# A change to a kernel

A Trainium2 kernel in raw Bass. Each change is traced through the code before it is run; then its result is given, and at the end why.

## The inputs

From the reference program:

~~~python
kernel_name = 'mk_xattn_ffn_d1_seqx_r8_cd3f0d'
~~~

The reference program's inputs, by name, type and shape:

~~~text
x: float32 [4, 256, 256]
itok_BxS_13_99985: int32 [4, 256]
ctx_2048: float32 [4, 256, 256]
L0_ffn_router_weight: float32 [16, 256]
L0_ffn_e_bias: float32 [16]
L0_ffn_w_up: float32 [16, 256, 128]
L0_ffn_w_down: float32 [16, 128, 256]
L0_ffn_shared_up: float32 [256, 512]
L0_ffn_shared_down: float32 [512, 256]
~~~

## The kernel

This version passes the check below.

~~~python
import concourse.bass as bass
from concourse import mybir
from contextlib import ExitStack
F32, F32R, BF16, I32 = mybir.dt.float32, mybir.dt.float32r, mybir.dt.bfloat16, mybir.dt.int32
ALU, ACT = mybir.AluOpType, mybir.ActivationFunctionType
AXX = mybir.AxisListType.X
P = 128
TOKENS, D = 1024, 256
KB = D // P
NT = TOKENS // P
CHUNKS, CT = 2, 4
CW = CT * P
E1, F1, VOCAB = 4, 256, 12500
PER_EXPERT = VOCAB // E1
E2, F2, K2 = 16, 128, 2
GROUPS, GE = 4, 4
SH = 512
SB = SH // P
EPS = 1e-5
OUT_PARTS = [(0, 1), (1, 3), (3, 5), (5, 7), (7, 8)]
X_PARTS = [(0, CT), (CT, NT)]
ROW = D + 2
SLOT_TILES = (K2 * TOKENS - E2) // P + E2
OUT_OF_BOUNDS = 4096
CONSTS = 18
NXS = 4
STEPS = CHUNKS * E1
NBLK = 2 * STEPS
NG = 8
FIRST = 5
UNROLL = 2 * NXS
MAIN = 3
AFTER = FIRST + MAIN * UNROLL
def build(nc, x, token_ids, ctx_w, router_w, e_bias, w_up, w_down, shared_up, shared_down, out):
    ctx = ExitStack()
    with ctx:
        def sb(name, shape, dt=F32):
            return ctx.enter_context(nc.sbuf_tensor(name, shape, dt))
        def sem(name):
            return ctx.enter_context(nc.semaphore(name))
        slots = nc.dram_tensor("slots", [SLOT_TILES * P, ROW], F32, kind="Internal").ap()
        routed = nc.dram_tensor("routed", [K2 * TOKENS, D], F32, kind="Internal").ap()
        X = sb("X", [P, NT, D])
        rows = sb("rows", [P, NT * K2 * ROW])
        rows_v = rows[:, :].rearrange("p (t k r) -> p t k r", t=NT, k=K2)
        back = rows[:, 0:NT * K2 * D].rearrange("p (t r) -> p t r", t=NT)
        XThi = sb("XThi", [P, KB, TOKENS], F32R)
        XTlo = sb("XTlo", [P, KB, TOKENS], F32R)
        ctx_raw = sb("ctx_raw", [P, E1 * KB, D])
        WThi = sb("WThi", [P, E1, KB, F1], F32R)
        WTlo = sb("WTlo", [P, E1, KB, F1], F32R)
        rw_raw = sb("rw_raw", [P, D])
        RWhi = sb("RWhi", [P, KB, P], F32R)
        RWlo = sb("RWlo", [P, KB, P], F32R)
        bias = sb("bias", [P, E2])
        su_raw = sb("su_raw", [P, KB, SH])
        SUhi = sb("SUhi", [P, KB, SH], F32R)
        SUlo = sb("SUlo", [P, KB, SH], F32R)
        sd_raw = sb("sd_raw", [P, SB, D])
        SDhi = sb("SDhi", [P, SB, D], F32R)
        SDlo = sb("SDlo", [P, SB, D], F32R)
        WU = sb("WU", [P, E2 * KB * F2])
        WD = sb("WD", [P, E2 * D])
        ids = sb("ids", [NT, P], I32)
        tile_code = sb("tile_code", [NT, P], BF16)
        code = sb("code", [P, TOKENS], BF16)
        sg = sb("sg", [P, 4, CW])
        sq = sb("sq", [P, 4, CW])
        act1 = sb("act1", [P, 4, CW])
        Ghi = sb("Ghi", [P, NG, CW], F32R)
        Glo = sb("Glo", [P, NG, CW], F32R)
        yTs = sb("yTs", [P, KB, CW])
        logits_T = yTs[0:E2]
        stats = sb("stats", [P, NT, 6])
        mv = sb("mv", [P, NT, 2])
        rstd = sb("rstd", [P, NT])
        shift = sb("shift", [P, NT])
        var = sb("var", [P, NT])
        minus_half_var = sb("minus_half_var", [P, NT])
        half_way = sb("half_way", [P, NT])
        guess = sb("guess", [P, NT], I32)
        XS = sb("XS", [P, NXS, ROW])
        meta = sb("meta", [P, SLOT_TILES * 2], I32)
        XST = sb("XST", [P, 2, D])
        R = sb("R", [P, 2, P])
        AT = sb("AT", [P, 2, P])
        Y = ctx_raw[:, 0:NXS, :]
        WU_now = ctx_raw[:, NXS:NXS + 2, :]
        WD_now = ctx_raw[:, NXS + 2:NXS + 4, :]
        dest = sb("dest", [P, NXS], I32)
        ident = sb("ident", [P, P])
        ident_b = sb("ident_b", [NT, NT], BF16)
        before = sb("before", [P, P], BF16)
        ones = sb("ones", [P, P], BF16)
        lower_group = sb("lower_group", [P, GROUPS, GROUPS])
        expert_no = sb("expert_no", [P, E2])
        starts = sb("starts", [P, NT])
        tile_no = sb("tile_no", [1, 32])
        pad_row = sb("pad_row", [P, ROW])
        ones_f = sb("ones_f", [P, E2])
        SC = sb("SC", [P, NT, E2])
        biased = sb("biased", [P, NT, E2])
        pairs = sb("pairs", [P, NT * GROUPS, 6])
        gscore = sb("gscore", [P, NT, GROUPS])
        beats = sb("beats", [P, NT, GROUPS, GROUPS])
        ties = sb("ties", [P, NT, GROUPS, GROUPS])
        grank = sb("grank", [P, NT, GROUPS])
        masked = sb("masked", [P, NT, E2])
        top = sb("top", [P, NT, 8])
        top_i = sb("top_i", [P, NT, 8], mybir.dt.uint32)
        cand = sb("cand", [P, K2, NT, E2])
        hit = sb("hit", [P, K2, NT, E2])
        chosen = sb("chosen", [P, NT, E2], BF16)
        pv = sb("pv", [P, K2, NT])
        psum_w = sb("psum_w", [P, NT])
        over = sb("over", [P, E2, NT])
        tiles_of = sb("tiles_of", [P, E2])
        ends = sb("ends", [P, E2 + 1])
        first, tiles_to = ends[:, 0:E2], ends[:, 1:E2 + 1]
        picked = sb("picked", [P, K2, NT, E2])
        place = sb("place", [P, NT, E2])
        spot = sb("spot", [P, K2, NT])
        spot_i = sb("spot_i", [P, K2, NT], I32)
        past = yTs[0:1, 0, :].rearrange("p (n e) -> p n e", e=E2)
        texp = sb("texp", [1, 32])
        texp_i = sb("texp_i", [1, 32], I32)
        misc = [ctx.enter_context(nc.psum_tensor(f"misc{i}", [P, CW], F32)) for i in range(2)]
        H = [ctx.enter_context(nc.psum_tensor(f"H{i}", [P, CW], F32)) for i in range(4)]
        YT = [ctx.enter_context(nc.psum_tensor(f"YT{i}", [P, CW], F32)) for i in range(2)]
        SD_BANKS = [YT[0], YT[1], misc[0], misc[1]]
        W_BANKS = [H[2], H[3], YT[0], YT[1]]
        x_in = [sem(f"x_in{part}") for part in range(len(X_PARTS))]
        ids_in, ctx_in, rw_in, bias_in = sem("ids_in"), [sem(f"ctx_in{h}") for h in range(2)], sem("rw_in"), sem("bias_in")
        su_in, sd_in, wu_in, wd_in = sem("su_in"), sem("sd_in"), sem("wu_in"), sem("wd_in")
        pads_out = sem("pads_out")
        consts = sem("consts")
        dve_chain = sem("dve_chain")
        normed = [sem(f"normed{n}") for n in range(2 * CHUNKS)]
        moved = sem("moved")
        hi_done = sem("hi_done")
        misc_free = sem("misc_free")
        encoded = sem("encoded")
        codes_ready = sem("codes_ready")
        codes_saved = sem("codes_saved")
        w_moved = sem("w_moved")
        whi_done = sem("whi_done")
        wlo_done = sem("wlo_done")
        shi_done = sem("shi_done")
        slo_done = sem("slo_done")
        stats_ready = sem("stats_ready")
        copied = sem("copied")
        h_ready = sem("h_ready")
        sq_done = sem("sq_done")
        act_ready = sem("act_ready")
        ghi_done, glo_done = sem("ghi_done"), sem("glo_done")
        y_done = sem("y_done")
        yT_saved = sem("yT_saved")
        logits_ready = sem("logits_ready")
        logits_saved = sem("logits_saved")
        scored = sem("scored")
        chosen_ready = sem("chosen_ready")
        spots_ready = sem("spots_ready")
        weighed = sem("weighed")
        texp_ready = sem("texp_ready")
        sd_ready = sem("sd_ready")
        sd_added = sem("sd_added")
        rows_out = sem("rows_out")
        xs_in = [sem(f"xs_in{b}") for b in range(NXS)]
        y_out = [sem(f"y_out{b}") for b in range(NXS)]
        xt_ready, xt_saved = sem("xt_ready"), sem("xt_saved")
        up_picked, down_picked = sem("up_picked"), sem("down_picked")
        up_ready, r_ready, a_ready = sem("up_ready"), sem("r_ready"), sem("a_ready")
        down_ready, y_saved = sem("down_ready"), sem("y_saved")
        meta_ready, dest_ready = sem("meta_ready"), sem("dest_ready")
        scatters_begun = sem("scatters_begun")
        back_in = [sem(f"back_in{q}") for q in range(len(OUT_PARTS))]
        out_ready = sem("out_ready")
        out_done = sem("out_done")
        U_X = [[0, 1], [2, 3]]
        U_RW = 4
        U_BACK = [[5, 6], [7, 8]]
        U_X2 = [[9, 10], [11, 12]]
        U_LOGITS = 13
        U_RANK = 14
        SPLITS = [0, 1, 2, 3, 4, 9, 10, 11, 12]
        def bank_of(u):
            if u in U_X2[0]:
                return H[U_X2[0].index(u)]
            return YT[U_X2[1].index(u)] if u in U_X2[1] else misc[u % 2]
        x_t = x.rearrange("b (s p) d -> p (b s) d", p=P)
        out_t = out.rearrange("b (s p) d -> p (b s) d", p=P)
        routed_t = routed.rearrange("(t p k) d -> p t (k d)", p=P, k=K2)
        slots_t = slots.rearrange("(n p) r -> n p r", p=P)
        block = ctx.enter_context(nc.Block())
        @block.sync
        def _(sp):
            for part, (t0, t1) in enumerate(X_PARTS):
                sp.dma_start(X[:, t0:t1, :], x_t[:, t0:t1, :]).then_inc(x_in[part], 16)
            sp.dma_start(ids[:], token_ids.rearrange("b (s p) -> (b s) p", p=P)).then_inc(ids_in, 16)
            sp.dma_start(su_raw[:], shared_up.rearrange("(k p) n -> p k n", p=P)).then_inc(su_in, 16)
            sp.dma_start(sd_raw[:], shared_down.rearrange("(k p) n -> p k n", p=P)).then_inc(sd_in, 16)
            sp.dma_start(WU[:].rearrange("p (e k f) -> p e k f", e=E2, k=KB),
                         w_up.rearrange("e (k p) f -> p e k f", p=P)).then_inc(wu_in, 16)
            sp.dma_start(WD[:].rearrange("p (e d) -> p e d", e=E2),
                         w_down.rearrange("e p d -> p e d")).then_inc(wd_in, 16)
            sp.wait_ge(rows_out, 16 * K2 * NT)
            def load(n, rows_of, b):
                if not (isinstance(n, int) and n < NXS):
                    sp.wait_ge(xt_ready, n - NXS + 1)
                    sp.wait_ge(meta_ready, n - NXS + 1)
                sp.dma_start(XS[:, b, :], rows_of).then_inc(xs_in[b], 16)
            for n in range(NXS):
                load(n, slots_t[n], n)
            with sp.Fori(1, SLOT_TILES // NXS) as i:
                for b in range(NXS):
                    load(NXS * i + b, slots[bass.ds(NXS * P * i + b * P, P), :], b)
            for n in range(SLOT_TILES // NXS * NXS, SLOT_TILES):
                load(n, slots_t[n], n % NXS)
            for b in range(NXS):
                sp.wait_ge(y_out[b], 16 * ((SLOT_TILES - 1 - b) // NXS + 1))
            for q, (t0, t1) in enumerate(OUT_PARTS):
                sp.dma_start(back[:, t0:t1, :], routed_t[:, t0:t1, :]).then_inc(back_in[q], 16)
            for q, (t0, t1) in enumerate(OUT_PARTS):
                sp.wait_ge(out_ready, q + 1)
                sp.dma_start(out_t[:, t0:t1, :], X[:, t0:t1, :]).then_inc(out_done, 16)
            sp.wait_ge(out_done, 16 * len(OUT_PARTS))
            sp.wait_ge(pads_out, 16)
        @block.gpsimd
        def _(pool):
            n = [0]
            def const(ins):
                n[0] += 1
                ins.then_inc(consts, 1)
            const(pool.memset(rw_raw[:], 0.0))
            const(pool.memset(ends[:, 0:1], 0.0))
            const(pool.memset(ident[:], 0.0))
            const(pool.memset(ident_b[:], 0.0))
            const(pool.memset(before[:], 1.0))
            const(pool.memset(lower_group[:], 1.0))
            const(pool.memset(pad_row[:], 0.0))
            const(pool.memset(ones[:], 1.0))
            const(pool.memset(ones_f[:], 1.0))
            pool.wait_ge(consts, n[0])
            const(pool.affine_select(out=ident[:], in_=ident[:], compare_op=ALU.not_equal, fill=1.0, base=0,
                                     pattern=[[-1, P]], channel_multiplier=1))
            const(pool.affine_select(out=ident_b[:], in_=ident_b[:], compare_op=ALU.not_equal, fill=1.0, base=0,
                                     pattern=[[-1, NT]], channel_multiplier=1))
            const(pool.affine_select(out=before[:], in_=before[:], compare_op=ALU.is_gt, fill=0.0, base=0,
                                     pattern=[[1, P]], channel_multiplier=-1))
            const(pool.affine_select(out=lower_group[:], in_=lower_group[:], compare_op=ALU.is_gt, fill=0.0,
                                     base=0, pattern=[[1, GROUPS], [-1, GROUPS]], channel_multiplier=0))
            const(pool.memset(pad_row[:, D + 1:D + 2].bitcast(I32), OUT_OF_BOUNDS))
            const(pool.iota(expert_no[:], pattern=[[1, E2]], base=0, channel_multiplier=0,
                            allow_small_or_imprecise_dtypes=True))
            const(pool.iota(starts[:], pattern=[[P, NT]], base=0, channel_multiplier=0,
                            allow_small_or_imprecise_dtypes=True))
            const(pool.iota(tile_no[:], pattern=[[1, 32]], base=0, channel_multiplier=0,
                            allow_small_or_imprecise_dtypes=True))
            const(pool.iota(rows_v[:, :, :, D + 1:D + 2].bitcast(I32),
                            pattern=[[K2 * P, NT], [1, K2], [0, 1]], base=0, channel_multiplier=K2))
            assert n[0] == CONSTS
            for k, (raw, hi, lo, landed) in enumerate(((su_raw, SUhi, SUlo, su_in), (sd_raw, SDhi, SDlo, sd_in))):
                pool.wait_ge(landed, 16)
                pool.tensor_copy(hi[:], raw[:]).then_inc(shi_done, 1)
                pool.wait_ge(shi_done, k + 1)
                pool.tensor_tensor(lo[:], raw[:], hi[:].bitcast(F32), ALU.subtract).then_inc(slo_done, 1)
            pool.wait_ge(consts, CONSTS)
            pool.wait_ge(wu_in, 16)
            pool.wait_ge(wd_in, 16)
            pool.dma_start(slots.rearrange("(n p) r -> p n r", p=P),
                           pad_row[:].unsqueeze(1).broadcast_to([P, SLOT_TILES, ROW])).then_inc(pads_out, 16)
            for t in range(NT):
                pool.wait_ge(normed[CHUNKS + t // CT], CT)
                pool.tensor_copy(rows_v[:, t, 1, 0:D], rows_v[:, t, 0, 0:D]).then_inc(copied, 1)
            pool.wait_ge(pads_out, 16)
            pool.wait_ge(weighed, K2)
            pool.wait_ge(spots_ready, 1)
            pool.wait_ge(copied, NT)
            for t in range(NT):
                for k in range(K2):
                    pool.indirect_dma_start(
                        slots, bass.IndirectOffsetOnAxis(ap=spot_i[:, k, t:t + 1], axis=0),
                        rows_v[:, t, k, :], None, bounds_check=SLOT_TILES * P - 1,
                        oob_is_err=False).then_inc(rows_out, 16)
            def scatter(b, n):
                pool.wait_ge(y_saved, n + 1)
                pool.wait_ge(dest_ready, n + 1)
                pool.sem_inc(scatters_begun, 1)
                pool.indirect_dma_start(
                    routed, bass.IndirectOffsetOnAxis(ap=dest[:, b:b + 1], axis=0),
                    Y[:, b, :], None, bounds_check=K2 * TOKENS - 1, oob_is_err=False).then_inc(y_out[b], 16)
            with pool.Fori(0, SLOT_TILES // NXS) as i:
                for b in range(NXS):
                    scatter(b, NXS * i + b)
            for n_ in range(SLOT_TILES // NXS * NXS, SLOT_TILES):
                scatter(n_ % NXS, n_)
        @block.tensor
        def _(pe):
            def use(u):
                if u in U_X2[1]:
                    pe.wait_ge(yT_saved, 4 * CHUNKS)
                elif u in U_X2[0]:
                    pe.wait_ge(sq_done, NBLK)
                elif u >= 2:
                    before_it = u - 2 if u < U_LOGITS else u - 6
                    pe.wait_ge(misc_free, before_it + 1)
                return bank_of(u)
            def transpose_x(c, kb, u, call):
                bank = use(u)
                pe.wait_ge(normed[call], CT)
                for j in range(CT):
                    last = pe.transpose(bank[:, j * P:(j + 1) * P],
                                        rows_v[:, c * CT + j, 0, kb * P:(kb + 1) * P], ident[:])
                last.then_inc(moved, 1)
            def spread_codes(c):
                pe.wait_ge(wlo_done, c + 1)
                for j in range(CT):
                    t = c * CT + j
                    last = pe.matmul(H[2 + c][:, j * P:(j + 1) * P], ident_b[:, t:t + 1].broadcast_to([NT, P]),
                                     tile_code[:], start=True, stop=True)
                last.then_inc(codes_ready, 1)
            def transpose_w(e):
                for kb in range(KB):
                    for ib in range(KB):
                        last = pe.transpose(W_BANKS[e][:, kb * F1 + ib * P:kb * F1 + (ib + 1) * P],
                                            ctx_raw[:, e * KB + ib, kb * P:(kb + 1) * P], ident[:])
                last.then_inc(w_moved, 1)
            def split_product(dst, pairs_of, sg_check=False):
                terms = [t for (ahi, alo, bhi, blo) in pairs_of for t in ((ahi, bhi), (ahi, blo), (alo, bhi))]
                for j, (a, b) in enumerate(terms):
                    last = pe.matmul(dst, a, b, start=(j == 0), stop=(j == len(terms) - 1))
                return last
            def hidden(s):
                c, e = divmod(s, E1)
                if e == 0:
                    for kb in range(KB):
                        u = SPLITS.index(U_X[c][kb]) + 1
                        pe.wait_ge(hi_done, u)
                        pe.wait_ge(misc_free, U_X[c][kb] + 1)
                pe.wait_ge(whi_done, e + 1)
                pe.wait_ge(wlo_done, e + 1)
                for b in range(2):
                    n = 2 * s + b
                    if n >= 4:
                        pe.wait_ge(sq_done, n - 3)
                    elif n >= 2:
                        pe.wait_ge(codes_saved, n - 1)
                    w = slice(b * P, (b + 1) * P)
                    cw = slice(c * CW, (c + 1) * CW)
                    split_product(H[n % 4][:], [(WThi[:, e, kb, w], WTlo[:, e, kb, w],
                                                 XThi[:, kb, cw], XTlo[:, kb, cw]) for kb in range(KB)]
                                  ).then_inc(h_ready, 1)
            def project(s):
                c, e = divmod(s, E1)
                if e == 0:
                    if c:
                        pe.wait_ge(yT_saved, 4 * c)
                    else:
                        pe.wait_ge(wlo_done, E1)
                for b in range(2):
                    n = 2 * s + b
                    pe.wait_ge(ghi_done, n + 1)
                    pe.wait_ge(glo_done, n + 1)
                    for db in range(KB):
                        w = slice(db * P, (db + 1) * P)
                        g = n % NG
                        terms = ((WThi, Ghi), (WThi, Glo), (WTlo, Ghi))
                        for j, (a, gg) in enumerate(terms):
                            last = pe.matmul(YT[db][:], a[:, e, b, w], gg[:, g, :],
                                             start=(e == 0 and b == 0 and j == 0),
                                             stop=(e == E1 - 1 and b == 1 and j == 2))
                last.then_inc(y_done, 1)
            def transpose_back(c):
                for half in range(2):
                    bank = use(U_BACK[c][half])
                    pe.wait_ge(yT_saved, 4 * c + 2 * half + 2)
                    for j in range(2):
                        for db in range(KB):
                            t = 2 * half + j
                            last = pe.transpose(bank[:, j * D + db * P:j * D + (db + 1) * P],
                                                yTs[:, db, t * P:(t + 1) * P], ident[:])
                    last.then_inc(moved, 1)
            def route(c):
                if c == 0:
                    pe.wait_ge(sq_done, NBLK)
                for u in (U_RW, U_X2[c][1]):
                    pe.wait_ge(hi_done, SPLITS.index(u) + 1)
                    pe.wait_ge(misc_free, u + 1)
                cw = slice(c * CW, (c + 1) * CW)
                split_product(H[2 + c][:], [(RWhi[:, kb, :], RWlo[:, kb, :], XThi[:, kb, cw], XTlo[:, kb, cw])
                                            for kb in range(KB)]).then_inc(logits_ready, 1)
            def route_back(c):
                bank = use(U_LOGITS) if c == 0 else bank_of(U_LOGITS)
                pe.wait_ge(logits_saved, c + 1)
                for j in range(CT):
                    t = c * CT + j
                    last = pe.transpose(bank[:, t * E2:(t + 1) * E2], logits_T[:, c, j * P:(j + 1) * P],
                                        ident[0:E2, 0:E2])
                if c == CHUNKS - 1:
                    last.then_inc(moved, 1)
            def shared_up_blocks(c, blocks):
                for ib in blocks:
                    n = NBLK + SB * c + ib
                    pe.wait_ge(slo_done, 1)
                    pe.wait_ge(misc_free, U_X2[0][1] + 1)
                    if n % 4 >= 2:
                        pe.wait_ge(logits_saved, CHUNKS)
                    pe.wait_ge(sq_done, n - 3)
                    w = slice(ib * P, (ib + 1) * P)
                    cw = slice(c * CW, (c + 1) * CW)
                    split_product(H[n % 4][:], [(SUhi[:, kb, w], SUlo[:, kb, w],
                                                 XThi[:, kb, cw], XTlo[:, kb, cw]) for kb in range(KB)]
                                  ).then_inc(h_ready, 1)
            def shared_down_tiles(c):
                pe.wait_ge(slo_done, 2)
                pe.wait_ge(misc_free, U_X2[1][1] + 1)
                pe.wait_ge(ghi_done, NBLK + SB * (c + 1))
                pe.wait_ge(glo_done, NBLK + SB * (c + 1))
                for j in range(CT):
                    t = c * CT + j
                    if t >= 4:
                        pe.wait_ge(sd_added, t - 3)
                    elif t >= 2:
                        pe.wait_ge(misc_free, U_RANK + 1)
                    tw = slice(j * P, (j + 1) * P)
                    g = [(NBLK + SB * c + ib) % NG for ib in range(SB)]
                    split_product(SD_BANKS[t % 4][:, 0:D], [(Ghi[:, g[ib], tw], Glo[:, g[ib], tw],
                                                       SDhi[:, ib, :], SDlo[:, ib, :]) for ib in range(SB)]
                                  ).then_inc(sd_ready, 1)
            pe.wait_ge(consts, CONSTS)
            pe.wait_ge(ctx_in[0], 16)
            transpose_w(0)
            transpose_w(1)
            pe.wait_ge(ctx_in[1], 16)
            transpose_w(2)
            for kb in range(KB):
                transpose_x(0, kb, U_X[0][kb], 0)
            pe.wait_ge(encoded, 1)
            for c in range(CHUNKS):
                spread_codes(c)
            transpose_w(3)
            hidden(0)
            hidden(1)
            hidden(2)
            for kb in range(KB):
                transpose_x(1, kb, U_X[1][kb], 1)
            project(0)
            hidden(3)
            project(1)
            bank = use(U_RW)
            pe.wait_ge(rw_in, 16)
            for kb in range(KB):
                last = pe.transpose(bank[:, kb * P:(kb + 1) * P], rw_raw[:, kb * P:(kb + 1) * P], ident[:])
            last.then_inc(moved, 1)
            hidden(4)
            project(2)
            hidden(5)
            project(3)
            hidden(6)
            transpose_back(0)
            project(4)
            hidden(7)
            project(5)
            project(6)
            project(7)
            transpose_back(1)
            for kb in range(KB):
                transpose_x(0, kb, U_X2[0][kb], 2)
            route(0)
            for kb in range(KB):
                transpose_x(1, kb, U_X2[1][kb], 3)
            route_back(0)
            shared_up_blocks(0, (0,))
            route(1)
            shared_up_blocks(0, (1,))
            route_back(1)
            shared_up_blocks(0, (2,))
            bank = use(U_RANK)
            pe.wait_ge(chosen_ready, 1)
            ranks = bank[:, 0:NT * E2]
            pe.matmul(ranks, before[:], chosen[:].rearrange("p t e -> p (t e)"), start=True, stop=False)
            for t in range(NT - 1):
                pe.matmul(bank[:, (t + 1) * E2:NT * E2].rearrange("p (t e) -> p t e", e=E2), ones[:],
                          chosen[:, t:t + 1, :].broadcast_to([P, NT - 1 - t, E2]),
                          start=False, stop=(t == NT - 2))
            for t in range(NT):
                last = pe.matmul(bank[:, NT * E2:(NT + 1) * E2], ones[:], chosen[:, t, :],
                                 start=(t == 0), stop=(t == NT - 1))
            last.then_inc(moved, 1)
            shared_up_blocks(0, (3,))
            shared_up_blocks(1, range(SB))
            shared_down_tiles(0)
            shared_down_tiles(1)
            def slot_transpose(base, k):
                n = base + k
                pe.wait_ge(xs_in[k % NXS], NXS * n + (16 - NXS * (k % NXS)))
                if not (isinstance(base, int) and n < 2):
                    pe.wait_ge(xt_saved, n - 1)
                for kb in range(KB):
                    last = pe.transpose(misc[k % 2][:, kb * P:(kb + 1) * P],
                                        XS[:, k % NXS, kb * P:(kb + 1) * P], ident[:])
                last.then_inc(xt_ready, 1)
            def slot_up(base, k):
                n = base + k
                pe.wait_ge(xt_saved, n + 1)
                pe.wait_ge(up_picked, n + 1)
                if not (isinstance(base, int) and n < 2):
                    pe.wait_ge(r_ready, n - 1)
                for kb in range(KB):
                    last = pe.matmul(H[k % 2][:, 0:P], WU_now[:, k % 2, kb * F2:(kb + 1) * F2],
                                     XST[:, k % 2, kb * P:(kb + 1) * P], start=(kb == 0), stop=(kb == KB - 1))
                last.then_inc(up_ready, 1)
            def slot_down(base, k):
                n = base + k
                pe.wait_ge(a_ready, n + 1)
                pe.wait_ge(down_picked, n + 1)
                if not (isinstance(base, int) and n < 2):
                    pe.wait_ge(y_saved, n - 1)
                pe.matmul(YT[k % 2][:, 0:D], AT[:, k % 2, :], WD_now[:, k % 2, :],
                          start=True, stop=True).then_inc(down_ready, 1)
            pe.wait_ge(misc_free, U_RANK + 1)
            pe.wait_ge(sd_added, NT)
            pe.wait_ge(sq_done, NBLK + CHUNKS * SB)
            def slot_step(base, k):
                at = (lambda m: 0 <= base + m < SLOT_TILES) if isinstance(base, int) else (lambda m: True)
                if at(k):
                    slot_up(base, k)
                if at(k - 1):
                    slot_down(base, k - 1)
                if at(k + 2):
                    slot_transpose(base, k + 2)
            slot_transpose(0, 0)
            slot_transpose(0, 1)
            for n in range(FIRST):
                slot_step(0, n)
            with pe.Fori(0, MAIN) as i:
                for k in range(FIRST, FIRST + UNROLL):
                    slot_step(UNROLL * i, k)
            for n in range(AFTER, SLOT_TILES + 1):
                slot_step(0, n)
        @block.scalar
        def _(act):
            for h in range(2):
                act.dma_start(ctx_raw[:, h * E1:(h + 1) * E1, :],
                              ctx_w.rearrange("e (b p) d -> p (e b) d", p=P)[:, h * E1:(h + 1) * E1, :]
                              ).then_inc(ctx_in[h], 16)
            act.wait_ge(consts, 1)
            act.dma_start(rw_raw[0:E2, :], router_w).then_inc(rw_in, 16)
            act.dma_start(bias[:], e_bias.rearrange("(o e) -> o e", o=1).broadcast_to([P, E2])
                          ).then_inc(bias_in, 16)
            def split_hi(u, dst):
                act.wait_ge(moved, u + 1)
                src = bank_of(u)[:]
                if len(dst.shape) == 3:
                    src = bank_of(u)[:, 0:dst.shape[1] * dst.shape[2]].rearrange("p (k n) -> p k n", k=dst.shape[1])
                nc.scalar.activation(dst, src, ACT.Copy).then_inc(hi_done, 1)
            def x_hi(c, uses):
                for kb in range(KB):
                    split_hi(uses[kb], XThi[:, kb, c * CW:(c + 1) * CW])
            def take(n, func):
                act.wait_ge(h_ready, n + 1)
                if n >= 4:
                    act.wait_ge(act_ready, n - 3)
                i = nc.scalar.activation(sg[:, n % 4, :], H[n % 4][:], func)
                if func == ACT.Relu:
                    i.then_inc(sq_done, 1)
                    return
                nc.scalar.activation(sq[:, n % 4, :], H[n % 4][:], ACT.Square).then_inc(sq_done, 1)
            def act_hi(n):
                act.wait_ge(act_ready, n + 1)
                if n >= NG:
                    act.wait_ge(y_done, (n - NG) // 2 + 1)
                nc.scalar.activation(Ghi[:, n % NG, :], act1[:, n % 4, :], ACT.Copy).then_inc(ghi_done, 1)
            def take_step(s):
                for b in range(2):
                    take(2 * s + b, ACT.Sigmoid)
            def hi_step(s):
                for b in range(2):
                    act_hi(2 * s + b)
            def save_y(c):
                act.wait_ge(y_done, E1 * (c + 1))
                if c:
                    act.wait_ge(moved, U_BACK[c - 1][1] + 1)
                for half in range(2):
                    w = slice(half * 2 * P, (half + 1) * 2 * P)
                    for db in range(KB):
                        nc.scalar.activation(yTs[:, db, w], YT[db][:, w], ACT.Copy).then_inc(yT_saved, 1)
            def apply_norm(call, tiles=CT):
                c = call % CHUNKS
                act.wait_ge(stats_ready, call + 1)
                for t in range(c * CT, c * CT + tiles):
                    nc.scalar.activation(rows_v[:, t, 0, 0:D], X[:, t, :], ACT.Identity, bias=shift[:, t:t + 1],
                                         scale=rstd[:, t:t + 1]).then_inc(normed[call], 1)
            def w_hi(e):
                act.wait_ge(w_moved, e + 1)
                nc.scalar.activation(WThi[:, e], W_BANKS[e][:].rearrange("p (k n) -> p k n", k=KB),
                                     ACT.Copy).then_inc(whi_done, 1)
            def save_logits(c):
                act.wait_ge(logits_ready, c + 1)
                act.wait_ge(moved, U_BACK[1][1] + 1)
                nc.scalar.activation(logits_T[:, c, :], H[2 + c][0:E2, :], ACT.Copy).then_inc(logits_saved, 1)
            def scores():
                act.wait_ge(moved, U_LOGITS + 1)
                nc.scalar.activation(SC[:], bank_of(U_LOGITS)[:, 0:NT * E2].rearrange("p (t e) -> p t e", e=E2),
                                     ACT.Sigmoid).then_inc(scored, 1)
            w_hi(0)
            w_hi(1)
            apply_norm(0, 2)
            x_hi(0, U_X[0])
            w_hi(2)
            for c in range(CHUNKS):
                act.wait_ge(codes_ready, c + 1)
                nc.scalar.activation(code[:, c * CW:(c + 1) * CW], H[2 + c][:], ACT.Copy).then_inc(codes_saved, 1)
            take_step(0)
            w_hi(3)
            apply_norm(1)
            hi_step(0)
            take_step(1)
            x_hi(1, U_X[1])
            hi_step(1)
            take_step(2)
            hi_step(2)
            take_step(3)
            split_hi(U_RW, RWhi[:])
            hi_step(3)
            take_step(4)
            take_step(5)
            hi_step(4)
            save_y(0)
            take_step(6)
            hi_step(5)
            hi_step(6)
            take_step(7)
            hi_step(7)
            save_y(1)
            x_hi(0, U_X2[0])
            apply_norm(3, 2)
            save_logits(0)
            x_hi(1, U_X2[1])
            take(NBLK, ACT.Relu)
            act_hi(NBLK)
            save_logits(1)
            scores()
            for ib in range(1, SB):
                take(NBLK + ib, ACT.Relu)
            for ib in range(1, SB):
                act_hi(NBLK + ib)
            for ib in range(SB):
                take(NBLK + SB + ib, ACT.Relu)
            for ib in range(SB):
                act_hi(NBLK + SB + ib)
            def slot_save_x(base, k):
                n = base + k
                act.wait_ge(xt_ready, n + 1)
                if not (isinstance(base, int) and n < 2):
                    act.wait_ge(up_ready, n - 1)
                nc.scalar.activation(XST[:, k % 2, :], misc[k % 2][:, 0:D], ACT.Copy).then_inc(xt_saved, 1)
            def slot_relu(base, k):
                n = base + k
                act.wait_ge(up_ready, n + 1)
                if not (isinstance(base, int) and n < 2):
                    act.wait_ge(a_ready, n - 1)
                nc.scalar.activation(R[:, k % 2, :], H[k % 2][:, 0:P], ACT.Relu).then_inc(r_ready, 1)
            def slot_save_y(base, k):
                n = base + k
                act.wait_ge(down_ready, n + 1)
                act.wait_ge(meta_ready, n + 1)
                if not (isinstance(base, int) and n < NXS):
                    act.wait_ge(y_out[k % NXS], NXS * n - NXS * (k % NXS))
                nc.scalar.activation(Y[:, k % NXS, :], YT[k % 2][:, 0:D], ACT.Copy,
                                     scale=meta[:, bass.ds(2 * n, 1)].bitcast(F32)).then_inc(y_saved, 1)
            def slot_step(base, k):
                at = (lambda m: 0 <= base + m < SLOT_TILES) if isinstance(base, int) else (lambda m: True)
                if at(k):
                    slot_relu(base, k)
                if at(k - 1):
                    slot_save_y(base, k - 1)
                if at(k + 2):
                    slot_save_x(base, k + 2)
            slot_save_x(0, 0)
            slot_save_x(0, 1)
            for n in range(FIRST):
                slot_step(0, n)
            with act.Fori(0, MAIN) as i:
                for k in range(FIRST, FIRST + UNROLL):
                    slot_step(UNROLL * i, k)
            for n in range(AFTER, SLOT_TILES + 1):
                slot_step(0, n)
        @block.vector
        def _(dve):
            chain = [0]
            def then(ins):
                chain[0] += 1
                ins.then_inc(dve_chain, 1)
                return chain[0]
            def after(count):
                dve.wait_ge(dve_chain, count)
            def settle():
                dve.wait_ge(dve_chain, chain[0])
            def link(ins):
                then(ins)
                settle()
            V = nc.vector
            def apply_norm(call, t):
                V.tensor_scalar(rows_v[:, t, 0, 0:D], X[:, t, :], mv[:, t, 0:1], rstd[:, t:t + 1], ALU.subtract,
                                ALU.mult).then_inc(normed[call], 1)
            def norm_stats(t):
                then(V.bn_stats(stats[:, t, :], X[:, t, :]))
            def norm_scale(c):
                settle()
                for t in range(c * CT, (c + 1) * CT):
                    then(V.bn_aggr(mv[:, t, :], stats[:, t, :]))
                settle()
                cs = slice(c * CT, (c + 1) * CT)
                y, z = rstd[:, cs], half_way[:, cs]
                then(V.tensor_scalar(minus_half_var[:, cs], mv[:, cs, 1], EPS, -0.5, ALU.add, ALU.mult))
                link(V.tensor_scalar(var[:, cs], mv[:, cs, 1], EPS, None, ALU.add))
                link(V.tensor_scalar(guess[:, cs], var[:, cs].bitcast(I32), 1, None, ALU.arith_shift_right))
                link(V.tensor_scalar(y.bitcast(I32), guess[:, cs], -1.0, float(0x5F3759DF), ALU.mult, ALU.add))
                link(V.tensor_tensor(var[:, cs], y, y, ALU.mult))
                link(V.tensor_tensor(var[:, cs], var[:, cs], minus_half_var[:, cs], ALU.mult))
                link(V.scalar_tensor_tensor(out=z, in0=var[:, cs], scalar=5 / 3, in1=var[:, cs], op0=ALU.add,
                                            op1=ALU.mult))
                link(V.scalar_tensor_tensor(out=z, in0=z, scalar=1.25, in1=y, op0=ALU.add, op1=ALU.mult))
                link(V.tensor_tensor(var[:, cs], z, z, ALU.mult))
                link(V.scalar_tensor_tensor(out=var[:, cs], in0=var[:, cs], scalar=3.375, in1=minus_half_var[:, cs],
                                            op0=ALU.mult, op1=ALU.mult))
                link(V.scalar_tensor_tensor(out=y, in0=var[:, cs], scalar=2.25, in1=z, op0=ALU.add, op1=ALU.mult))
                V.scalar_tensor_tensor(out=shift[:, cs], in0=mv[:, cs, 0], scalar=-1.0, in1=y, op0=ALU.mult,
                                       op1=ALU.mult).then_inc(stats_ready, 1)
            def w_lo(e):
                dve.wait_ge(whi_done, e + 1)
                V.tensor_tensor(WTlo[:, e], W_BANKS[e][:].rearrange("p (k n) -> p k n", k=KB),
                                WThi[:, e].bitcast(F32), ALU.subtract).then_inc(wlo_done, 1)
            def split_lo(u, hi, lo):
                dve.wait_ge(hi_done, SPLITS.index(u) + 1)
                src = bank_of(u)[:]
                if len(hi.shape) == 3:
                    src = bank_of(u)[:, 0:hi.shape[1] * hi.shape[2]].rearrange("p (k n) -> p k n", k=hi.shape[1])
                V.tensor_tensor(lo, src, hi.bitcast(F32), ALU.subtract).then_inc(misc_free, 1)
            def x_lo(c, uses):
                for kb in range(KB):
                    cw = slice(c * CW, (c + 1) * CW)
                    split_lo(uses[kb], XThi[:, kb, cw], XTlo[:, kb, cw])
            def encode():
                dve.wait_ge(ids_in, 16)
                link(V.tensor_scalar(tile_code[:], ids[:], float(PER_EXPERT), None, ALU.is_ge))
                for e in range(2, E1):
                    link(V.scalar_tensor_tensor(out=tile_code[:], in0=ids[:], scalar=float(e * PER_EXPERT),
                                                in1=tile_code[:], op0=ALU.is_ge, op1=ALU.add))
                dve.sem_inc(encoded, 1)
            def act_lo(n):
                dve.wait_ge(ghi_done, n + 1)
                if n >= NG:
                    dve.wait_ge(y_done, (n - NG) // 2 + 1)
                V.tensor_tensor(Glo[:, n % NG, :], act1[:, n % 4, :], Ghi[:, n % NG, :].bitcast(F32),
                                ALU.subtract).then_inc(glo_done, 1)
            def act_step(s):
                c, e = divmod(s, E1)
                cw = slice(c * CW, (c + 1) * CW)
                dve.wait_ge(codes_saved, c + 1)
                for b in range(2):
                    n = 2 * s + b
                    dve.wait_ge(sq_done, n + 1)
                    then(V.scalar_tensor_tensor(out=sg[:, n % 4, :], in0=code[:, cw], scalar=float(e),
                                                in1=sg[:, n % 4, :], op0=ALU.is_equal, op1=ALU.mult))
                settle()
                for b in range(2):
                    n = 2 * s + b
                    if n >= 4:
                        dve.wait_ge(ghi_done, n - 3)
                        dve.wait_ge(glo_done, n - 3)
                    V.tensor_tensor(act1[:, n % 4, :], sg[:, n % 4, :], sq[:, n % 4, :],
                                    ALU.mult).then_inc(act_ready, 1)
            def lo_step(s):
                for b in range(2):
                    act_lo(2 * s + b)
            def shared_act(n):
                dve.wait_ge(sq_done, n + 1)
                dve.wait_ge(ghi_done, n - 3)
                dve.wait_ge(glo_done, n - 3)
                V.tensor_tensor(act1[:, n % 4, :], sg[:, n % 4, :], sg[:, n % 4, :], ALU.mult).then_inc(act_ready, 1)
            def add_back(c):
                for half in range(2):
                    u = U_BACK[c][half]
                    t = c * CT + 2 * half
                    dve.wait_ge(moved, u + 1)
                    V.tensor_tensor(X[:, t:t + 2, :].rearrange("p t d -> p (t d)"), misc[u % 2][:],
                                    X[:, t:t + 2, :].rearrange("p t d -> p (t d)"), ALU.add).then_inc(misc_free, 1)
                dve.wait_ge(misc_free, U_BACK[c][1] + 1)
            def choose():
                dve.wait_ge(scored, 1)
                V.tensor_tensor(biased[:], SC[:], bias[:].unsqueeze(1).broadcast_to([P, NT, E2]),
                                ALU.add).then_inc(misc_free, 1)
                dve.wait_ge(misc_free, U_LOGITS + 1)
                s4 = biased[:].rearrange("p t (g e) -> p (t g) e", g=GROUPS)
                then(V.tensor_tensor(pairs[:, :, 0:3], s4[:, :, 0:3], s4[:, :, 1:4], ALU.add))
                then(V.tensor_tensor(pairs[:, :, 3:5], s4[:, :, 0:2], s4[:, :, 2:4], ALU.add))
                link(V.tensor_tensor(pairs[:, :, 5:6], s4[:, :, 0:1], s4[:, :, 3:4], ALU.add))
                link(V.tensor_reduce(gscore[:].rearrange("p t g -> p (t g)"), pairs[:], AXX, ALU.max))
                other = gscore[:].unsqueeze(2).broadcast_to([P, NT, GROUPS, GROUPS])
                own = gscore[:].unsqueeze(3).broadcast_to([P, NT, GROUPS, GROUPS])
                then(V.tensor_tensor(ties[:], other, own, ALU.is_equal))
                beaten = then(V.tensor_tensor(beats[:], other, own, ALU.is_gt))
                after(beaten - 1)
                link(V.tensor_tensor(ties[:], ties[:],
                                     lower_group[:].unsqueeze(1).broadcast_to([P, NT, GROUPS, GROUPS]), ALU.mult))
                link(V.tensor_tensor(beats[:], beats[:], ties[:], ALU.add))
                link(V.tensor_reduce(grank[:], beats[:], AXX, ALU.add))
                link(V.scalar_tensor_tensor(
                    out=masked[:].rearrange("p t (g e) -> p (t g) e", g=GROUPS),
                    in0=grank[:].rearrange("p t g -> p (t g)").unsqueeze(2).broadcast_to([P, NT * GROUPS, GE]),
                    scalar=2.0, in1=s4, op0=ALU.is_lt, op1=ALU.mult))
                link(V.tensor_scalar(masked[:], masked[:], 0.0, None, ALU.add))
                best = [then(V.max(top[:, t, :], masked[:, t, :])) for t in range(NT)]
                for t in range(NT):
                    after(best[t])
                    then(V.max_index(top_i[:, t, :], top[:, t, :], masked[:, t, :]))
                settle()
                for k in range(K2):
                    then(V.tensor_tensor(hit[:, k], expert_no[:].unsqueeze(1).broadcast_to([P, NT, E2]),
                                         top_i[:, :, k:k + 1].broadcast_to([P, NT, E2]), ALU.is_equal))
                settle()
                V.tensor_tensor(chosen[:], hit[:, 0], hit[:, 1], ALU.add).then_inc(chosen_ready, 1)
            def weigh_and_place():
                w = then(V.tensor_tensor(picked[:], hit[:], SC[:].unsqueeze(1).broadcast_to([P, K2, NT, E2]),
                                         ALU.mult))
                after(w)
                w = then(V.tensor_reduce(pv[:], picked[:], AXX, ALU.add))
                after(w)
                w = then(V.tensor_tensor(psum_w[:], pv[:, 0], pv[:, 1], ALU.add))
                rank_bank = bank_of(U_RANK)
                dve.wait_ge(moved, U_RANK + 1)
                s = then(V.tensor_tensor(over[:],
                                         rank_bank[:, NT * E2:(NT + 1) * E2].unsqueeze(2).broadcast_to([P, E2, NT]),
                                         starts[:].unsqueeze(1).broadcast_to([P, E2, NT]), ALU.is_gt))
                after(w)
                w = then(V.tensor_scalar(psum_w[:], psum_w[:], 1e-20, None, ALU.add))
                after(s)
                s = then(V.tensor_reduce(tiles_of[:], over[:], AXX, ALU.add))
                after(w)
                w = then(V.reciprocal(psum_w[:], psum_w[:]))
                after(s)
                s = then(V.tensor_tensor_scan(tiles_to, ones_f[:], tiles_of[:], 0.0, ALU.mult, ALU.add))
                after(w)
                for k in range(K2):
                    V.tensor_tensor(rows_v[:, :, k, D], pv[:, k], psum_w[:], ALU.mult).then_inc(weighed, 1)
                after(s)
                V.scalar_tensor_tensor(out=place[:], in0=first.unsqueeze(1).broadcast_to([P, NT, E2]),
                                       scalar=float(P), in1=rank_bank[:, 0:NT * E2].rearrange("p (t e) -> p t e", e=E2),
                                       op0=ALU.mult, op1=ALU.add).then_inc(misc_free, 1)
                dve.wait_ge(misc_free, U_RANK + 1)
                link(V.tensor_tensor(cand[:], hit[:], place[:].unsqueeze(1).broadcast_to([P, K2, NT, E2]), ALU.mult))
                link(V.tensor_reduce(spot[:], cand[:], AXX, ALU.add))
                V.tensor_copy(spot_i[:], spot[:]).then_inc(spots_ready, 1)
            dve.wait_ge(x_in[0], 16)
            for t in range(CT):
                norm_stats(t)
            norm_scale(0)
            for t in (2, 3):
                apply_norm(0, t)
            encode()
            w_lo(0)
            w_lo(1)
            x_lo(0, U_X[0])
            w_lo(2)
            dve.wait_ge(x_in[1], 16)
            for t in range(CT, NT):
                norm_stats(t)
            norm_scale(1)
            act_step(0)
            w_lo(3)
            lo_step(0)
            act_step(1)
            x_lo(1, U_X[1])
            lo_step(1)
            act_step(2)
            lo_step(2)
            act_step(3)
            split_lo(U_RW, RWhi[:], RWlo[:])
            lo_step(3)
            act_step(4)
            act_step(5)
            lo_step(4)
            add_back(0)
            act_step(6)
            lo_step(5)
            lo_step(6)
            act_step(7)
            norm_stats(0)
            norm_stats(1)
            lo_step(7)
            norm_stats(2)
            norm_stats(3)
            norm_scale(0)
            dve.wait_ge(bias_in, 16)
            dve.wait_ge(consts, CONSTS)
            for t in range(CT):
                apply_norm(2, t)
            add_back(1)
            for t in range(CT, NT):
                norm_stats(t)
            x_lo(0, U_X2[0])
            norm_scale(1)
            for t in (6, 7):
                apply_norm(3, t)
            x_lo(1, U_X2[1])
            shared_act(NBLK)
            act_lo(NBLK)
            choose()
            weigh_and_place()
            for n in range(NBLK + 1, NBLK + SB):
                shared_act(n)
            link(V.tensor_tensor(past, tiles_to[0:1].unsqueeze(1).broadcast_to([1, 32, E2]),
                                 tile_no[:].unsqueeze(2).broadcast_to([1, 32, E2]), ALU.is_le))
            link(V.tensor_reduce(texp[:], past, AXX, ALU.add))
            V.tensor_scalar(texp_i[:], texp[:], float(E2 - 1), None, ALU.min).then_inc(texp_ready, 1)
            def add_shared(t):
                dve.wait_ge(sd_ready, t + 1)
                V.tensor_tensor(X[:, t, :], SD_BANKS[t % 4][:, 0:D], X[:, t, :], ALU.add).then_inc(sd_added, 1)
            for n in range(NBLK + 1, NBLK + SB):
                act_lo(n)
            for n in range(NBLK + SB, NBLK + 2 * SB):
                shared_act(n)
            for t in range(2):
                add_shared(t)
            for n in range(NBLK + SB, NBLK + 2 * SB):
                act_lo(n)
            for t in range(2, NT):
                add_shared(t)
            def slot_meta(base, k):
                n = base + k
                dve.wait_ge(xs_in[k % NXS], NXS * n + (16 - NXS * (k % NXS)))
                V.tensor_copy(meta[:, bass.ds(2 * n, 2)], XS[:, k % NXS, D:D + 2].bitcast(I32)
                              ).then_inc(meta_ready, 1)
            def slot_act(base, k):
                n = base + k
                dve.wait_ge(r_ready, n + 1)
                if not (isinstance(base, int) and n < 2):
                    dve.wait_ge(down_ready, n - 1)
                V.tensor_tensor(AT[:, k % 2, :], R[:, k % 2, :], R[:, k % 2, :], ALU.mult).then_inc(a_ready, 1)
            def slot_dest(base, k):
                n = base + k
                dve.wait_ge(meta_ready, n + 1)
                if not (isinstance(base, int) and n < NXS):
                    dve.wait_ge(y_out[k % NXS], NXS * n - NXS * (k % NXS))
                V.tensor_copy(dest[:, k % NXS:k % NXS + 1], meta[:, bass.ds(2 * n + 1, 1)]).then_inc(dest_ready, 1)
            def experts(n, count):
                return nc.values_load_multi_w_load_instructions(
                    texp_i[0:1, bass.ds(n, count)], engines=[mybir.EngineType.DVE], min_val=0, max_val=E2 - 1,
                    skip_runtime_bounds_check_because="a count of experts, clamped to E2 - 1 where it is made")[1]
            def pick_up(base, k, e):
                n = base + k
                if not (isinstance(base, int) and n < 2):
                    dve.wait_ge(up_ready, n - 1)
                V.tensor_copy(WU_now[:, k % 2, :], WU[:, bass.ds(e * (KB * F2), KB * F2)]).then_inc(up_picked, 1)
            def pick_down(base, k, e):
                n = base + k
                if not (isinstance(base, int) and n < 2):
                    dve.wait_ge(down_ready, n - 1)
                V.tensor_copy(WD_now[:, k % 2, :], WD[:, bass.ds(e * D, D)]).then_inc(down_picked, 1)
            def slot_picks(base, k, e1, e2):
                at = (lambda m: 0 <= base + m < SLOT_TILES) if isinstance(base, int) else (lambda m: True)
                if at(k + 2):
                    pick_up(base, k + 2, e2)
                    slot_meta(base, k + 2)
                if at(k - 1):
                    slot_dest(base, k - 1)
                if at(k + 1):
                    pick_down(base, k + 1, e1)
            dve.wait_ge(wu_in, 16)
            dve.wait_ge(wd_in, 16)
            dve.wait_ge(texp_ready, 1)
            e = experts(0, FIRST + 2)
            for n in range(2):
                pick_up(0, n, e[n])
                slot_meta(0, n)
            pick_down(0, 0, e[0])
            for n in range(FIRST):
                slot_act(0, n)
                slot_picks(0, n, e[n + 1], e[n + 2])
            with dve.Fori(0, MAIN) as i:
                slot_act(UNROLL * i, FIRST)
                e = experts(UNROLL * i + (FIRST + 1), UNROLL + 1)
                for j in range(UNROLL):
                    if j:
                        slot_act(UNROLL * i, FIRST + j)
                    slot_picks(UNROLL * i, FIRST + j, e[j], e[j + 1])
            slot_act(0, AFTER)
            e = experts(AFTER + 1, SLOT_TILES - AFTER - 1) + (None, None, None)
            for n in range(AFTER, SLOT_TILES + 1):
                if AFTER < n < SLOT_TILES:
                    slot_act(0, n)
                slot_picks(0, n, e[n - AFTER], e[n - AFTER + 1])
            for q, (t0, t1) in enumerate(OUT_PARTS):
                tw = slice(t0, t1)
                dve.wait_ge(back_in[q], 16)
                link(V.tensor_tensor(X[:, tw, :], X[:, tw, :], back[:, tw, 0:D], ALU.add))
                V.tensor_tensor(X[:, tw, :], X[:, tw, :], back[:, tw, D:2 * D], ALU.add).then_inc(out_ready, 1)
_INS = ["x", "itok_BxS_13_99985", "ctx_2048", "L0_ffn_router_weight", "L0_ffn_e_bias", "L0_ffn_w_up",
        "L0_ffn_w_down", "L0_ffn_shared_up", "L0_ffn_shared_down"]
def kernel(**inputs):
    import numpy as _np
    import concourse.bacc as _bacc
    from concourse import mybir as _mybir
    from concourse.bass_utils import run_bass_kernel_spmd as _run
    nc = _bacc.Bacc("TRN2", target_bir_lowering=False, num_devices=1)
    arrays, args = {}, []
    for name in _INS:
        a = _np.ascontiguousarray(inputs[name])
        arrays[f"in_{name}"] = a
        args.append(nc.dram_tensor(f"in_{name}", a.shape, _mybir.dt.from_np(a.dtype), kind="ExternalInput").ap())
    args.append(nc.dram_tensor("out_0", (4, 256, 256), _mybir.dt.float32, kind="ExternalOutput").ap())
    build(nc, *args)
    r = _run(nc, [arrays], core_ids=[0])
    return r.results[0]["out_0"]
~~~

## The check

Each version is built for the chip and then run in the instruction-level simulator with its race detector on. The run must end, and the outputs must be finite and agree with the reference within bounds. A version can fail by a data race, a semaphore race, a deadlock, NaN or inf, wrong values, a read of memory that it has not written, or a refusal by the build. The simulator fills memory that was never written with NaN and refuses most reads of bytes that still belong to an earlier tile.

## Change 1, to the kernel above

~~~diff
--- before.py
+++ after.py
@@ -418,6 +418,8 @@
                 pe.wait_ge(glo_done, NBLK + SB * (c + 1))
                 for j in range(CT):
                     t = c * CT + j
+                    if t == NT - 3:
+                        pe.wait_ge(rows_out, 16 * (K2 * NT - 2))
                     if t >= 4:
                         pe.wait_ge(sd_added, t - 3)
                     elif t >= 2:
~~~

### Trace

1. The diff has one hunk, in `shared_down_tiles(c)` on the tensor queue. Before the existing waits of the `j` loop it adds `if t == NT - 3: pe.wait_ge(rows_out, 16 * (K2 * NT - 2))`. It touches one semaphore, `rows_out`. No buffer, PSUM bank, shape or index changes.

2. Values: NT = 8 and K2 = 2, so the branch is taken at t = 5 and the threshold is 16 * 14 = 224. With c = 0, t runs 0 to 3 and the branch is never taken. With c = 1, t = 4 skips it, t = 5 takes it once, and t = 6 and 7 skip it. The neighbouring wait at t = 5 is `pe.wait_ge(sd_added, t - 3)`, which is 2.

3. Who increments `rows_out`? Only the gpsimd loop `for t in range(NT): for k in range(K2): pool.indirect_dma_start(...).then_inc(rows_out, 16)`. That is 16 scatters of 16 each, with a final value of 256. The threshold 224 is reachable, and nothing clears the semaphore.

4. Can the new wait close a cycle? The scatters wait on `pads_out` 16, `weighed` 2, `spots_ready` 1 and `copied` 8.
   - `weighed` and `spots_ready` come from `weigh_and_place()` on the vector queue, which needs `moved` at U_RANK + 1 = 15.
   - The tensor queue issues that matmul group before `shared_up_blocks(0, (3,))`, so before either `shared_down_tiles` call.
   - `weigh_and_place()` also precedes `add_shared` on the vector queue, so it needs no `sd_ready`.
   - `copied` needs `normed[2]` and `normed[3]` at 4 each. Those come from the scalar and vector queues before the shared blocks.
   - `pads_out` needs `consts`, `wu_in` and `wd_in`, which are loads from the sync queue. The sync queue stops at `rows_out` 256 only after issuing them.

   No edge returns from t = 5, so there is no deadlock.

5. What does holding the tensor queue at t = 5 delay? `sd_ready` 6 and beyond arrive later, so `add_shared(5)` and its successors are later. The slot phase starts later through `sd_added` NT. The slot loads on sync need only `rows_out` 256 for the first four tiles. These are delays without a new dependency back to the scatters.

6. Does the value 224 have one meaning? Between consecutive scatters of the gpsimd loop there is no wait. All four waits stand before the loop, so all 16 transfers can be in flight together on one semaphore.
   - The Trainium skill's DMA page states that a DMA's sixteen engines finish independently, each posting +1, and that two DMAs in flight sharing one semaphore let a later one's early completions fill the count of an earlier one.
   - It asks for one semaphore per in-flight slot, and says nothing orders DMAs across the 16 engines.

   So 224 can be reached by scatters 0 to 13, by 2 to 15, or by partial counts from all sixteen. At 14 of 16 transfers the threshold is met by different sets of increments.

7. Is this closed elsewhere by the time t = 5 is reached? The tensor queue has run `shared_up_blocks(1, ...)` and five down tiles, and in time the scatters may well be over. Time is not an ordering, however. The only earlier wait for their completion is `sp.wait_ge(rows_out, 16 * K2 * NT)` on sync, and nothing makes the tensor queue follow it at t = 5. The last two scatters stay unordered with the new wait.

8. Contrast with other DMA counts.
   - `rows_out` at 256 on sync is the full total, so only all sixteen together meet it.
   - `out_done` is waited at its full total.
   - `xs_in[b]` and `y_out[b]` are split by slot. For `xs_in[b]`, the load of tile n + 4 waits on `xt_ready` and `meta_ready` of tile n, which follow the waits on the earlier count.
   - For `y_out[b]`, scatter n + 4 waits on `y_saved`, which follows the wait on scatter n.

   These partial counts therefore each have one possible set of increments, a property that the new wait lacks.

9. Does the early pass harm data? The matmuls at t = 5 read `Ghi`, `Glo`, `SDhi` and `SDlo` and write `SD_BANKS[1]`, guarded by `ghi_done`, `glo_done`, `slo_done` and `sd_added`. None of these bytes belongs to the scatters, which read `rows` and write `slots`. The values are unaffected, so neither a data race nor wrong numbers follows.

10. Weighing: deadlock, data and bounds suspicions close. What remains is a partial wait of 224 out of 256 on sixteen unordered DMAs sharing one semaphore, which different increments can meet on any schedule. The forecast is a report of a semaphore race on `rows_out`. The residual chance of a pass lies in the checker treating transfers of one gpsimd queue as ordered.

Verdict before the run: it fails with a semaphore race (chance of passing: 12 in 100).

### Result

The version failed with a semaphore race.

~~~text
SemaphoreRace: PE (I-877) waits for semaphore $147 rows_out >= 224, which can be met by Pool (I-204) (incremented it to 16), Pool (I-207) (incremented it to 32), Pool (I-210) (incremented it to 48), Pool (I-213) (incremented it to 64), Pool (I-216) (incremented it to 80), Pool (I-219) (incremented it to 96), Pool (I-222) (incremented it to 112), Pool (I-225) (incremented it to 128), Pool (I-228) (incremented it to 144), Pool (I-231) (incremented it to 160), Pool (I-234) (incremented it to 176), Pool (I-237) (incremented it to 192), Pool (I-240) (incremented it to 208), Pool (I-243) (incremented it to 224) and also by Pool (I-210) (incremented it to 48), Pool (I-213) (incremented it to 64), Pool (I-216) (incremented it to 80), Pool (I-219) (incremented it to 96), Pool (I-222) (incremented it to 112), Pool (I-225) (incremented it to 128), Pool (I-228) (incremented it to 144), Pool (I-231) 
~~~

## Trying a fix

Step 6 found it. The message names PE's wait, `rows_out >= 224`, with one set of Pool increments from I-204 and another from I-210; it is cut inside the second. A repair must order the last two scatters after the first fourteen; doing so on gpsimd keeps the threshold.

~~~diff
--- before.py
+++ after.py
@@ -278,4 +278,6 @@
             pool.wait_ge(copied, NT)
             for t in range(NT):
+                if t == NT - 1:
+                    pool.wait_ge(rows_out, 16 * (K2 * NT - 2))
                 for k in range(K2):
                     pool.indirect_dma_start(
~~~

Before t = 7, gpsimd has issued exactly fourteen scatters, so its wait for 224 needs all of them. The last two increments then follow those fourteen, which makes PE's wait for 224 unambiguous; 256 on sync remains the full total. The added wait needs only scatters already issued, so it closes no cycle. No buffer or semaphore is added. The remaining risk is a second report hidden by the first, which seems small. Chance of passing: 94 in 100.

The patched version passed the check.

The patch cures the fault and keeps the change's wait for 224. The pass confirms the order it adds and shows no hidden second fault; the patched version was not run on a chip. It gives up the overlap of the last two scatters with the first fourteen. The order it adds is not the only repair, although the text before the run says that a repair must add it: raising the tensor queue's threshold to 256, as on sync, would be another, untried here, at the cost of waiting for all sixteen.

## Why change 1 failed

For a wait for at least a count, an increment that the wait did not count is safe when it is ordered after the wait, or after the increments that the wait counted. It races when it is ordered after neither and the count can then be met by different sets of increments. The message reports such a wait, and the Trainium skill's DMA page, cited in step 6, gives the ground. Before the change, `rows_out` was waited for only at its full total, on sync.

On a chip the early pass would harm nothing here: the matmuls gated at t = 5 touch `Ghi`, `Glo`, `SDhi`, `SDlo` and a bank of `SD_BANKS`, none of them scatter bytes. Only the checker objects.

The trace in hindsight. The forecast was right, by the right cause. Step 6 decided it and holds. The result settles step 10's doubt: the checker does not treat the scatters of one Pool queue as completing in order. Step 4's finding of no deadlock agrees with the patched version, whose wait at the same place still needs fourteen scatters to complete, and which passes. One detail of step 4 is wrong: `consts` is incremented by gpsimd's own instructions and is not a load from the sync queue; the finding stands without it.

To carry over. When a wait is added on a semaphore that several unordered DMAs increment, check whether its threshold is the full total of those issued, or whether the later ones are ordered after the wait or after those it counts. Otherwise a partial total can be met by different transfers, even if the bytes guarded are unrelated.
